# A change to a kernel

A Trainium2 kernel in raw Bass. Each change is traced through the code before it is run; then its result is given, and at the end why.

## The inputs

From the reference program:

~~~python
kernel_name = 'mk_seq_postln_d1_jaxref_r4_386a6e'
_drawn_inputs = setup_inputs
def setup_inputs(seed: int=0):
    np.random.seed(seed)
    _w = jnp.asarray
    def _L0_attn_setup():
        import jax, jax.numpy as jnp
        import numpy as np
        B, N, D = (2, 1024, 512)
        H, DH, W = (8, 128, 128)
        SCALE = 8.0
        def _l2norm(t):
            return t / jnp.maximum(jnp.linalg.norm(t, axis=-1, keepdims=True), 1e-12)
        key = jax.random.key(seed)
        ks = jax.random.split(key, 5)
        return {'x': jax.random.normal(ks[0], (B, N, D), jnp.float32), 'Wq': jax.random.normal(ks[1], (H * DH, D), jnp.float32) * 0.02, 'Wkv': jax.random.normal(ks[2], (2 * H * DH, D), jnp.float32) * 0.02, 'q_scale': jnp.ones((DH,), jnp.float32), 'k_scale': jnp.ones((DH,), jnp.float32), 'Wg': jax.random.normal(ks[3], (H, D), jnp.float32) * 0.02, 'bg': jnp.zeros((H,), jnp.float32), 'Wo': jax.random.normal(ks[4], (D, H * DH), jnp.float32) * 0.02}
    _L0_attn_in = _L0_attn_setup()
    def _L0_ffn_setup():
        import jax, jax.numpy as jnp
        import numpy as np
        B, S, DIM = (2, 512, 512)
        INTER = 256
        E = 8
        K = 2
        N_SHARED = 1
        ROUTE_SCALE = 1.0
        key = jax.random.key(seed)
        ks = jax.random.split(key, 8)
        s_in = 1.0 / np.sqrt(DIM)
        s_hid = 1.0 / np.sqrt(INTER)
        return {'x': jax.random.normal(ks[0], (B, S, DIM), dtype=jnp.float32), 'gate_w': jax.random.normal(ks[1], (E, DIM), dtype=jnp.float32) * s_in, 'w1': jax.random.normal(ks[2], (E, INTER, DIM), dtype=jnp.float32) * s_in, 'w2': jax.random.normal(ks[3], (E, DIM, INTER), dtype=jnp.float32) * s_hid, 'w3': jax.random.normal(ks[4], (E, INTER, DIM), dtype=jnp.float32) * s_in, 'ws1': jax.random.normal(ks[5], (N_SHARED * INTER, DIM), dtype=jnp.float32) * s_in, 'ws2': jax.random.normal(ks[6], (DIM, N_SHARED * INTER), dtype=jnp.float32) * s_hid, 'ws3': jax.random.normal(ks[7], (N_SHARED * INTER, DIM), dtype=jnp.float32) * s_in}
    _L0_ffn_in = _L0_ffn_setup()
    _d = {'L0_attn_x': _L0_attn_in['x'], 'L0_attn_Wq': _L0_attn_in['Wq'], 'L0_attn_Wkv': _L0_attn_in['Wkv'], 'L0_attn_q_scale': _L0_attn_in['q_scale'], 'L0_attn_k_scale': _L0_attn_in['k_scale'], 'L0_attn_Wg': _L0_attn_in['Wg'], 'L0_attn_bg': _L0_attn_in['bg'], 'L0_attn_Wo': _L0_attn_in['Wo'], 'L0_ffn_gate_w': _L0_ffn_in['gate_w'], 'L0_ffn_w1': _L0_ffn_in['w1'], 'L0_ffn_w2': _L0_ffn_in['w2'], 'L0_ffn_w3': _L0_ffn_in['w3'], 'L0_ffn_ws1': _L0_ffn_in['ws1'], 'L0_ffn_ws2': _L0_ffn_in['ws2'], 'L0_ffn_ws3': _L0_ffn_in['ws3']}
    _x0 = _d['L0_attn_x']
    _d['L0_attn_x'] = jax.random.normal(jax.random.fold_in(jax.random.key(seed), 1), (4, 1024, 512), dtype=_x0.dtype)
    del _x0
    return _d
def setup_inputs(seed=0):
    import zlib
    import numpy as np
    out = dict(_drawn_inputs(seed))
    spreads = {'L0_attn_q_scale': (1.0, 0.6), 'L0_attn_k_scale': (1.0, 0.6), 'L0_attn_bg': (0.0, 0.8)}
    factors = {'L0_attn_Wq': 2.705, 'L0_attn_Wg': 5.837}
    for name, (base, spread) in spreads.items():
        noise = np.random.default_rng([zlib.crc32(name.encode()), seed]).standard_normal(out[name].shape)
        drawn = base * np.exp(spread * noise) if base else spread * noise
        out[name] = jnp.asarray(drawn.astype(out[name].dtype))
    for name, factor in factors.items():
        out[name] = (out[name] * factor).astype(out[name].dtype)
    return out
~~~

## The kernel

This version passes the check below. Parts that the changes do not touch are left out, as marked.

~~~python
from contextlib import ExitStack
import concourse.bass as bass
from concourse import mybir
ALU = mybir.AluOpType
ACT = mybir.ActivationFunctionType
F32 = mybir.dt.float32
F32R = mybir.dt.float32r
U32 = mybir.dt.uint32
I32 = mybir.dt.int32
AX_X = mybir.AxisListType.X
P = 128
D = 512
DC = D // P
H = 8
T = 4096
NT = T // P
BLOCKS = 8
E = 8
I = 256
IC = I // P
EPS = 1e-5
BIG = 1e38
GRP = 512
HPG = GRP // P
NX = (2 * T + E * (P - 1)) // P
NX += NX % 2
# ... lines 27 to 32 stand in the diff
    slot_d = nc.dram_tensor("slot_d", [NX * P, 2], F32, kind="Internal").ap()
    eo_d = nc.dram_tensor("eo_d", [2 * T + NX * P, D], F32, kind="Internal").ap()
    z_d = nc.dram_tensor("z_d", [T, D], F32, kind="Internal").ap()
    with ExitStack() as ctx:
        def sem(name):
            return ctx.enter_context(nc.semaphore(name))
        def sbuf(stack, name, shape, dt=F32):
            return stack.enter_context(nc.sbuf_tensor(name, shape, dt))
        bank = [ctx.enter_context(nc.psum_tensor(f"bank{i}", [P, GRP], F32)) for i in range(8)]
        psA, psS, psT, psO, psY = bank[0:2], bank[2:4], bank[4:6], bank[6], bank[7]
        ident = sbuf(ctx, "ident", [P, P])
        logits = sbuf(ctx, "logits", [P, NT, 2 * E])
        rstd = sbuf(ctx, "rstd", [P, 1])
        nhalf = sbuf(ctx, "nhalf", [P, HPG])
        bn6 = sbuf(ctx, "bn6", [P, 6])
        mv = sbuf(ctx, "mv", [P, 2])
        vareps = sbuf(ctx, "vareps", [P, 1])
        rec = sbuf(ctx, "rec", [P, NT, 2, 2])
        slot_u = sbuf(ctx, "slot_u", [P, 2, NT], U32)
        idx_u = sbuf(ctx, "idx_u", [P, NX], U32)
        dst_u = sbuf(ctx, "dst_u", [P, NX], U32)
        slot_f = sbuf(ctx, "slot_f", [P, 2, NX])
# ... lines 55 to 69 stand in the diff
        prevm = sbuf(sa, "prevm", [P, P])
        flag = sbuf(sa, "flag", [P, NT // 2])
        mask = sbuf(sa, "mask", [P, 2, 2, P])
        xt = sbuf(sa, "xt", [P, 2, DC, P])
        xh = sbuf(sa, "xh", [P, 2, DC, P], F32R)
        xl = sbuf(sa, "xl", [P, 2, DC, P], F32R)
        xr = sbuf(sa, "xr", [P, 2, D])
        sq = sbuf(sa, "sq", [P, GRP])
        ssum = sbuf(sa, "ssum", [P, HPG])
        ssmax = sbuf(sa, "ssmax", [P, HPG])
        rnorm = sbuf(sa, "rnorm", [P, HPG])
        qkn = sbuf(sa, "qkn", [P, 4, GRP])
        qT = sbuf(sa, "qT", [P, H, P])
        kT = sbuf(sa, "kT", [P, 2, H, P])
        vv = sbuf(sa, "vv", [P, 2, H, P])
        pp = sbuf(sa, "pp", [P, H, 2 * P])
# ... lines 86 to 92 stand in the diff
        gs = sbuf(sa, "gs", [P, H])
        pT = sbuf(sa, "pT", [P, HPG, 2 * P])
        oh = sbuf(sa, "oh", [P, H, P], F32R)
        ol = sbuf(sa, "ol", [P, H, P], F32R)
        x2h = sbuf(sa, "x2h", [P, DC, P], F32R)
        x2l = sbuf(sa, "x2l", [P, DC, P], F32R)
        stage = [pp[:, :, :].rearrange("p h (a c) -> p (h a c)", c=GRP // 2).rearrange("p (c n) -> p c n", n=GRP),
                 kT[:, :, :, :].rearrange("p s h d -> p (s h d)").rearrange("p (c n) -> p c n", n=GRP)]
        stage += [passing[:, i, :, :] for i in range(4)]
        sa.close()
        sb = ExitStack()
        s3 = ExitStack()
# ... lines 105 to 126 left out
        sbuf(s1, "to_the_last_two_experts", [P, ((E - 2) * IC * GRP * 4 - used) // 4])
        fs = sbuf(s1, "fs", [P, DC, GRP])
        s1.close()
        w2e = sbuf(sb, "w2e", [P, E, IC, GRP])
        sh13h = sbuf(sb, "sh13h", [P, DC, GRP], F32R)
        sh13l = sbuf(sb, "sh13l", [P, DC, GRP], F32R)
        sh2 = sbuf(sb, "sh2", [P, IC, GRP])
        bx = sbuf(sb, "bx", [P, 2, D])
        bh = sbuf(sb, "bh", [P, 2, DC, P], F32R)
        bl = sbuf(sb, "bl", [P, 2, DC, P], F32R)
# ... lines 137 to 145 left out
        w13h = sbuf(sb, "w13h", [P, E, DC, GRP], F32R)
        w13l = sbuf(sb, "w13l", [P, E, DC, GRP], F32R)
# ... lines 148 to 153 left out
        w_in = [sem(f"w_in{i}") for i in range(6)]
        w_hi = sem("w_hi")
        w_lo = sem("w_lo")
        wg_split = sem("wg_split")
        qks_s = sem("qks_s")
        xt_in = [sem(f"xt_in{i}") for i in range(2)]
        xr_in = [sem(f"xr_in{i}") for i in range(2)]
        x_hi = sem("x_hi")
        x_lo = sem("x_lo")
        proj = sem("proj")
        sq_s = sem("sq_s")
        ss_s = sem("ss_s")
# ... lines 166 to 172 stand in the diff
        tr_s = sem("tr_s")
        trev = sem("trev")
        sim_s = sem("sim_s")
        mask_s = sem("mask_s")
        masked = sem("masked")
        nmx_s = sem("nmx_s")
        exp_s = sem("exp_s")
        gden_s = sem("gden_s")
        gs_s = sem("gs_s")
        pn_s = sem("pn_s")
        pt_s = sem("pt_s")
        ptev = sem("ptev")
# ... lines 185 to 188 left out
        res_s = sem("res_s")
# ... lines 190 to 233 left out
        wres_s = sem("wres_s")
        eo_out = [sem(f"eo_out{i}") for i in range(2)]
        exo_out = [sem(f"exo_out{i}") for i in range(2)]
        g_in = [sem(f"g_in{i}") for i in range(2)]
        z_in = [sem(f"z_in{i}") for i in range(2)]
        y_s = sem("y_s")
        fbn = sem("fbn")
        fmv = sem("fmv")
        fve = sem("fve")
        frs = sem("frs")
        fnm = sem("fnm")
        o_s = sem("o_s")
# ... lines 246 to 253 stand in the diff
            return 7 * s + PROJ.index(name) + 1
        NW = 8
        def in_steps(eng, step):
            for s in range(4):
                step(s, s % 2)
            with eng.Fori(2, NT // 2) as i:
                step(2 * i, 0, middle=True)
                step(2 * i + 1, 1, middle=True)
            step(NT, 0)
            step(NT + 1, 1)
            step(NT + 2, 0)
        def settled(eng):
# ... lines 266 to 309 left out
        def _(sp):
            sp.dma_start(xt[:, 0, :, :], xT[:, 0:P].rearrange("(c p) n -> p c n", p=P)).then_inc(xt_in[0], 16)
            for n in range(NW):
                if n >= 6:
                    sp.wait_ge(w_lo, n - 5)
                if n < 6:
                    c0 = [0, H * P, GRP, H * P + GRP, 2 * H * P, 2 * H * P + GRP][n]
                    src = wqkvT[:, c0:c0 + GRP].rearrange("(c p) n -> p c n", p=P)
                else:
                    src = woT[(n - 6) * HPG * P:(n - 5) * HPG * P, :].rearrange("(c p) n -> p c n", p=P)
                sp.dma_start(stage[n % 6], src).then_inc(w_in[n % 6], 16)
            def weights(e, n, part):
# ... lines 322 to 324 left out
                c = slice(part * DC // 2, (part + 1) * DC // 2)
# ... lines 326 to 334 left out
            def step(s, par, middle=False):
                proj_on, attn_on, out_on, route_on = stages(s, middle)
                if not middle and s == NT:
                    sp.wait_ge(proj, 7 * NT)
# ... lines 339 to 354 left out
                if out_on:
# ... lines 356 to 359 left out
                if proj_on:
# ... lines 361 to 437 left out
        def _(pool):
            def split_x(s, par, first=False):
                pool.wait_ge(xt_in[par], 8 * (s - par) + 16)
                if not first:
                    pool.wait_ge(proj, 7 * (s - 1))
                settled(pool)
                pool.tensor_copy(xh[:, par, :, :], xt[:, par, :, :]).then_inc(x_hi, 1)
                pool.wait_ge(x_hi, s + 1)
                pool.tensor_tensor(xl[:, par, :, :], xt[:, par, :, :], xh[:, par, :, :].bitcast(F32), ALU.subtract)\
# ... lines 447 to 473 left out
            def routing_constants():
                pool.wait_ge(proj, 7 * NT)
# ... lines 476 to 491 left out
            def normalise(u, g):
                pool.wait_ge(gs_s, 2 * u + g + 1)
                pool.wait_ge(exp_s, 2 * u + g + 1)
                pool.tensor_tensor(pp[:, g * HPG:(g + 1) * HPG, :], pp[:, g * HPG:(g + 1) * HPG, :],
                                   gs[:, g * HPG:(g + 1) * HPG].unsqueeze(2).to_broadcast([P, HPG, 2 * P]),
                                   ALU.mult).then_inc(pn_s, 1)
            def step(s, par, middle=False):
                proj_on, attn_on, out_on, route_on = stages(s, middle)
                if proj_on:
                    power(4 * s, first=(not middle and s == 0))
                if attn_on:
                    normalise(s - 1, 0)
                if out_on:
                    pool.wait_ge(ve_s, s - 1)
                    pool.tensor_tensor(rstd[:, :], vareps[:, :], nhalf[:, 0:1], ALU.pow).then_inc(rstd_s, 1)
                if proj_on:
                    power(4 * s + 1)
                    power(4 * s + 2)
                if attn_on:
                    normalise(s - 1, 1)
                if proj_on:
# ... lines 513 to 555 left out
            def step(q, q0, half):
                if q0 % 2 and q0 < 2 * POOL_SPLITS:
# ... lines 558 to 560 left out
                    pool.tensor_tensor(w13l[:, e, :, :].rearrange("p a c n -> p (a c) n"), fs[:, :, :],
                                       w13h[:, e, :, :].rearrange("p a c n -> p (a c) n").bitcast(F32),
                                       ALU.subtract).then_inc(f_lo, 1)
# ... lines 564 to 577 left out
        def _(act):
            act.dma_start(wgs[:, 0, :, :], wgT.rearrange("(c p) n -> p c n", p=P)).then_inc(wg_in, 16)
            act.dma_start(wgs[:, 1, :, :], gateT.rearrange("(c p) n -> p c n", p=P)).then_inc(wg_in, 16)
            act.dma_start(bgb[:, :], bg.partition_broadcast(P)).then_inc(small_in, 16)
            act.dma_start(qks[:, :], qs.rearrange("(p a) -> p a", a=1)).then_inc(small_in, 16)
            act.dma_start(ksc[:, :], ks.rearrange("(p a) -> p a", a=1)).then_inc(small_in, 16)
            def weight_high(n):
                act.wait_ge(w_in[n % 6], 16 * (n // 6 + 1))
                if n < 6:
                    c0 = QKV_COLS[W_LOADS[n]]
                    dst = wh[:, :, c0:c0 + GRP]
                else:
                    act.wait_ge(w_lo, 6)
                    dst = woh[:, (n - 6) * HPG:(n - 5) * HPG, :]
# ... lines 592 to 598 stand in the diff
                act.activation(dst, fs[:, :, :], ACT.Copy).then_inc(f_hi, 1)
            def split_b(q, q0):
                par = q0 % 2
                act.wait_ge(tx_s, q + 1)
                if q0 >= 2:
                    act.wait_ge(h_s, q - 1)
                act.activation(bh[:, par, :, :], bank[par][:, :], ACT.Copy).then_inc(bx_hi, 1)
            def squares(s, j, n, first=False):
                act.wait_ge(proj, projected(s, PROJ_QK[j]))
                if not first:
                    act.wait_ge(ss_s, n)
                act.activation(sq[:, :], psA[j % 2][:, :], ACT.Square).then_inc(sq_s, 1)
            def heads_T(u, g, par, middle):
# ... lines 612 to 614 left out
                act.activation(qT[:, g * HPG:(g + 1) * HPG, :], psT[0][:, :], ACT.Copy, scale=qks[:, 0:1])\
# ... lines 616 to 619 left out
                act.activation(kT[:, par, g * HPG:(g + 1) * HPG, :], psT[1][:, :], ACT.Copy).then_inc(trev, 1)
            def exps(u, g):
                act.wait_ge(nmx_s, 2 * u + g + 1)
                for h in range(g * HPG, (g + 1) * HPG):
                    ins = act.activation(pp[:, h, :], pp[:, h, :], ACT.Exp, bias=nmx[:, h:h + 1],
                                         accum_out=esum[:, h:h + 1])
                ins.then_inc(exp_s, 1)
            def p_T(u, g, first):
                for b in range(2):
                    act.wait_ge(pt_s, 4 * u + 2 * g + b + 1)
                    if b == 0 and not first:
                        act.wait_ge(pv_s, 2 * u + g)
                    act.activation(pT[:, 2 * b:2 * b + 2, :], psT[b][:, :], ACT.Copy).then_inc(ptev, 1)
            def o_high(u, g, first):
                act.wait_ge(pv_s, 2 * u + g + 1)
                if not first:
                    act.wait_ge(wo_s, u)
                act.activation(oh[:, g * HPG:(g + 1) * HPG, :], psO[:, :], ACT.Copy).then_inc(o_hi, 1)
            def v_copy(s, g, par, wait):
# ... lines 639 to 646 stand in the diff
                first = not middle and s == 0
                u_first = not middle and s == 1
                if proj_on:
                    squares(s, 0, 4 * s, first=first)
                if first:
                    for n in (2, 3, 4):
                        weight_high(n)
                        squares(0, n - 1, n - 1)
                    for n in (5, 6, 7):
                        weight_high(n)
                    v_copy(0, 0, 0, False)
# ... lines 658 to 663 stand in the diff
                    squares(s, 1, 4 * s + 1)
                    squares(s, 2, 4 * s + 2)
                if attn_on:
                    exps(u, 1)
                if proj_on and not first:
                    squares(s, 3, 4 * s + 3)
                if attn_on:
                    p_T(u, 0, u_first)
                    o_high(u, 0, u_first)
                if proj_on and not first:
                    v_copy(s, 0, par, attn_on)
                if attn_on:
                    p_T(u, 1, False)
                    o_high(u, 1, u_first)
                if not middle and s == NT:
                    split_w(sh13h[:, :, :], 0)
                    split_b(0, 0)
                if out_on:
                    act.wait_ge(x2t_s, w + 1)
                    if middle or w >= 1:
                        act.wait_ge(lg_s, w)
# ... lines 685 to 694 stand in the diff
            act.activation(wide_t[1][:, :, :], wide_t[0][:, :, :], ACT.Exp).then_inc(rt_exp, 1)
            def combine(c, c0):
                if 2 <= c0 <= PAIRS + 1:
                    b = c0 % 2
                    act.wait_ge(fnm, c - 1)
                    for k in range(2):
                        if c0 >= 3:
                            act.wait_ge(o_out[k], 16 * (c - 2))
                        act.activation(oo[:, k, :], z_of(c - 2, c0 - 2)[:, k, :], ACT.Identity, bias=nm2[:, b, k:k + 1],
                                       scale=rs2[:, b, k:k + 1]).then_inc(o_s, 1)
            def step(q, q0, half):
                par = q0 % 2
                if q0 + 1 < NQ:
                    split_b(q + 1, q0 + 1)
                if q0 >= 1:
# ... lines 710 to 712 left out
                    act.activation(gT[:, 1 - par, :, :], bank[4 + 1 - par][:, 0:I], ACT.Copy).then_inc(gt_s, 1)
# ... lines 714 to 718 left out
                if q0 >= 1 and kind(q0 - 1) == "ex":
                    act.wait_ge(eo_s, q)
                    act.wait_ge(*stored(q - 3, q0 - 3))
                    act.activation(eo[:, 1 - par, :], bank[6 + 1 - par][:, :], ACT.Copy,
                                   scale=slot_w[:, bass.ds(row(q - 1, q0 - 1), 1)]).then_inc(wres_s, 1)
# ... lines 724 to 731 left out
        def _(pe):
            def turn_tokens(q, q0):
# ... lines 734 to 738 left out
                for c in range(DC):
                    mm = pe.transpose(bank[par][:, c * P:(c + 1) * P], bx[:, par, c * P:(c + 1) * P], ident[:, :])
                mm.then_inc(tx_s, 1)
# ... lines 742 to 745 left out
            def hidden(q, q0):
# ... lines 747 to 759 left out
                for c in range(DC):
                    for k, (a, b) in enumerate(((bh, hi), (bh, lo), (bl, hi))):
                        mm = pe.matmul(bank[2 + par][:, :], a[:, par, c, :], b[:, c, :], start=(c == 0 and k == 0),
                                       stop=(c == DC - 1 and k == 2))
                mm.then_inc(h_s, 1)
            def turn_g(q, q0):
# ... lines 766 to 769 left out
                for m in range(IC):
                    mm = pe.transpose(bank[4 + par][:, m * P:(m + 1) * P], gg[:, par, m * P:(m + 1) * P], ident[:, :])
                mm.then_inc(tg_s, 1)
            def expert_out(q, q0):
# ... lines 774 to 782 left out
                    pe.wait_ge(w2_in, 16 * E)
                if kind(q0) == "ex":
                    w2 = w2e[:, bass.ds(expert_at(row(q, q0)), 1), :, :].rearrange("p a c n -> p (a c) n")
                else:
                    w2 = sh2[:, :, :]
                for m in range(IC):
                    mm = pe.matmul(bank[6 + par][:, :], gT[:, par, m, :], w2[:, m, :], start=(m == 0), stop=(m == IC - 1))
                mm.then_inc(eo_s, 1)
            def count_choices():
                pe.wait_ge(b_const, 7)
                pe.wait_ge(rt, M_STEP)
                for n, sums in enumerate((tri, ones)):
# ... lines 795 to 832 stand in the diff
                if wait_read:
                    pe.wait_ge(v_s, 2 * NT)
                    pe.wait_ge(lg_read, v)
# ... lines 836 to 842 stand in the diff
                for b in range(2):
                    pe.wait_ge(scaled, 4 * u + 2 * g + b + 1)
                    if g == 1:
                        pe.wait_ge(trev, 4 * u + b + 1)
                    elif b == 0 and first is None:
                        pe.wait_ge(x2_lo, u - 1)
                        pe.wait_ge(ptev, 4 * u)
                    elif not first:
                        pe.wait_ge(ptev, 4 * u)
                    for h in range(HPG):
                        mm = pe.transpose(psT[b][:, h * P:(h + 1) * P], qkn[:, 2 * g + b, h * P:(h + 1) * P],
                                          ident[:, :])
                    mm.then_inc(tr_s, 1)
            def scores(u, g, first):
# ... lines 857 to 859 left out
                for b in range(2):
                    if not (first and g == 0):
                        pe.wait_ge(masked, 8 * u + 4 * (g - 1) + 2 * b + 2)
                    for hh in range(2):
                        h = g * HPG + 2 * b + hh
                        mm = pe.matmul(psS[b][:, hh * 2 * P:(hh + 1) * 2 * P], qT[:, h, :], kT[:, :, h, :],
                                       start=True, stop=True)
                    mm.then_inc(sim_s, 1)
            def turn_p(u, g):
                pe.wait_ge(pn_s, 2 * u + g + 1)
                for b in range(2):
# ... lines 871 to 874 left out
                    for hh in range(2):
                        for k in range(2):
                            mm = pe.transpose(psT[b][:, (2 * hh + k) * P:(2 * hh + k + 1) * P],
                                              pp[:, g * HPG + 2 * b + hh, k * P:(k + 1) * P], ident[:, :])
                    mm.then_inc(pt_s, 1)
            def values(u, g, first):
                pe.wait_ge(ptev, 4 * u + 2 * g + 2)
                pe.wait_ge(v_s, 2 * u + g + 1)
                if not (first and g == 0):
                    pe.wait_ge(o_lo, 2 * u + g)
                for hh in range(HPG):
                    for k in range(2):
# ... lines 887 to 898 stand in the diff
                                       stop=(h == H - 1 and k == 2))
                mm.then_inc(wo_s, 1)
            def turn_x2(w, par):
                pe.wait_ge(x2_s, w + 1)
                for c in range(DC):
                    mm = pe.transpose(psT[0][:, c * P:(c + 1) * P], xr[:, par, c * P:(c + 1) * P], ident[:, :])
                mm.then_inc(x2t_s, 1)
            def step(s, par, middle=False):
                proj_on, attn_on, out_on, route_on = stages(s, middle)
                u, w = s - 1, s - 2
                first = not middle and s == 0
                u_first = not middle and s == 1
                w_first = not middle and s == 2
                if not middle and s == NT + 1:
                    pe.wait_ge(v_s, 2 * NT)
                    turn_tokens(0, 0)
                if u_first:
                    pe.wait_ge(consts, 11)
                if proj_on:
# ... lines 918 to 931 stand in the diff
                if attn_on:
                    turn_qk(u, 1, u_first)
                if proj_on:
                    project(s, "k0", par, first, route_on)
                if attn_on:
                    scores(u, 1, u_first)
                if proj_on:
                    project(s, "q1", par, first)
                    project(s, "k1", par, first)
                if attn_on:
                    turn_p(u, 0)
                if proj_on:
                    project(s, "v0", par, first)
                if attn_on:
                    values(u, 0, u_first)
# ... lines 947 to 952 stand in the diff
                    if attn_on:
                        pe.wait_ge(ptev, 4 * u + 4)
                    turn_x2(w, par)
            in_steps(pe, step)
            pe.wait_ge(lg_read, NT)
            def step(q, q0, half):
                if q0 == S1 - 3:
                    pe.wait_ge(tok_in, 16)
                    pe.wait_ge(gt_s, S1 - 4)
                    for n in range(2):
                        pe.transpose(bank[SLOT_BANK][:, I + n * NX:I + (n + 1) * NX], slot_t[:, :, n], ident[0:NX, 0:NX])\
# ... lines 964 to 974 left out
            tile_steps(pe, step)
        @block.vector
        def _(dve):
            dve.memset(vv[:, 1, :, :], 0.0).then_inc(kv_clear, 1)
            def weight_low(n):
                dve.wait_ge(w_hi, n + 1)
                if n < 6:
                    c0 = QKV_COLS[W_LOADS[n]]
                    hi, lo = wh[:, :, c0:c0 + GRP], wl[:, :, c0:c0 + GRP]
                else:
                    hi, lo = (q[:, (n - 6) * HPG:(n - 5) * HPG, :] for q in (woh, wol))
# ... lines 986 to 992 stand in the diff
            dve.scalar_tensor_tensor(out=qks[:, :], in0=qks[:, :], scalar=8.0, in1=ksc[:, :],
                                     op0=ALU.mult, op1=ALU.mult).then_inc(qks_s, 1)
            def split_w(dst, hi, n):
                dve.wait_ge(f_hi, n + 1)
                dve.tensor_tensor(dst, fs[:, :, :], hi.bitcast(F32), ALU.subtract).then_inc(f_lo, 1)
            def split_b(q, q0):
                par = q0 % 2
                dve.wait_ge(bx_hi, q + 1)
                dve.tensor_tensor(bl[:, par, :, :].rearrange("p c n -> p (c n)"), bank[par][:, :],
                                  bh[:, par, :, :].rearrange("p c n -> p (c n)").bitcast(F32), ALU.subtract)\
                   .then_inc(bx_lo, 1)
            def sums(s, j, first=False):
# ... lines 1005 to 1008 left out
                dve.tensor_reduce(ssum[:, :], sq[:, :].rearrange("p (h d) -> p h d", d=P), AX_X, ALU.add)\
# ... lines 1010 to 1014 left out
            def scale(s, j, attn_on):
                n = 4 * s + j
                dve.wait_ge(rn_s, n + 1)
                if attn_on:
                    dve.wait_ge(tr_s, 4 * (s - 1) + j + 1)
                dve.tensor_tensor(qkn[:, j, :].rearrange("p (h d) -> p h d", d=P),
                                  psA[j % 2][:, :].rearrange("p (h d) -> p h d", d=P),
                                  rnorm[:, :].unsqueeze(2).to_broadcast([P, HPG, P]), ALU.mult).then_inc(scaled, 1)
            def mask_max(u, g, upar, first):
                for b in range(2):
# ... lines 1025 to 1029 left out
                    for hh in range(2):
                        h = g * HPG + 2 * b + hh
                        dve.tensor_tensor_reduce(
                            pp[:, h, :], psS[b][:, hh * 2 * P:(hh + 1) * 2 * P],
                            mask[:, upar, :, :].rearrange("p k j -> p (k j)"), 1.0, -3e38, ALU.add, ALU.max,
                            mx[:, h:h + 1]).then_inc(masked, 1)
                dve.wait_ge(masked, 8 * u + 4 * g + 4)
                dve.tensor_scalar(nmx[:, g * HPG:(g + 1) * HPG], mx[:, g * HPG:(g + 1) * HPG], -1.0, None, ALU.mult)\
                   .then_inc(nmx_s, 1)
            def gate_scale(u, g, first):
                c = slice(g * HPG, (g + 1) * HPG)
                dve.wait_ge(exp_s, 2 * u + g + 1)
                if g == 0:
                    dve.wait_ge(ez_s, u + 1)
                dve.scalar_tensor_tensor(out=gden[:, c], in0=ez[:, c], scalar=1.0, in1=esum[:, c],
                                         op0=ALU.add, op1=ALU.mult).then_inc(gden_s, 1)
                dve.wait_ge(gden_s, 2 * u + g + 1)
                if not first:
                    dve.wait_ge(pn_s, 2 * (u - 1) + g + 1)
                dve.reciprocal(gs[:, c], gden[:, c]).then_inc(gs_s, 1)
            def o_low(u, g):
                dve.wait_ge(o_hi, 2 * u + g + 1)
                dve.tensor_tensor(ol[:, g * HPG:(g + 1) * HPG, :].rearrange("p h d -> p (h d)"), psO[:, :],
# ... lines 1053 to 1067 stand in the diff
                    weight_low(j + 2)
# ... lines 1069 to 1074 stand in the diff
            def layernorm_stats(src, n, bn, m, v, prev):
                dve.bn_stats(bn6[:, :], src).then_inc(bn, 1)
                dve.wait_ge(bn, n + 1)
                settled(dve)
                dve.bn_aggr(mv[:, :], bn6[:, :]).then_inc(m, 1)
                dve.wait_ge(m, n + 1)
                if prev:
                    dve.wait_ge(prev, n)
                dve.tensor_scalar(vareps[:, :], mv[:, 1:2], EPS, None, ALU.add).then_inc(v, 1)
            def step(s, par, middle=False):
                proj_on, attn_on, out_on, route_on = stages(s, middle)
                u, w = s - 1, s - 2
                first = not middle and s == 0
                u_first = not middle and s == 1
                w_first = not middle and s == 2
                if first:
                    first_tile()
                    return
                if proj_on:
                    sums(s, 0)
                    scale(s, 0, attn_on)
                if route_on:
# ... lines 1097 to 1104 stand in the diff
                if out_on:
                    dve.wait_ge(wo_s, w + 1)
                    dve.wait_ge(xr_in[par], 8 * (w - par) + 16)
                    dve.tensor_tensor(xr[:, par, :], psY[:, :], xr[:, par, :], ALU.add).then_inc(res_s, 1)
                    dve.wait_ge(res_s, w + 1)
                    layernorm_stats(xr[:, par, :], w, bn_s, mv_s, ve_s, None if w_first else rstd_s)
                    dve.wait_ge(rstd_s, w + 1)
                    dve.tensor_scalar(xr[:, par, :], xr[:, par, :], mv[:, 0:1], rstd[:, 0:1], ALU.subtract, ALU.mult)\
                       .then_inc(x2_s, 1)
                if proj_on:
                    sums(s, 1)
                if attn_on:
                    mask_max(u, 1, 1 - par, u_first)
                if proj_on:
                    scale(s, 1, attn_on)
                    sums(s, 2)
                    scale(s, 2, attn_on)
                if attn_on:
                    gate_scale(u, 1, u_first)
                if proj_on:
                    sums(s, 3)
                    scale(s, 3, attn_on)
                if attn_on:
                    o_low(u, 0)
                    o_low(u, 1)
                if out_on:
                    dve.wait_ge(x2_hi, w + 1)
                    if not w_first:
                        dve.wait_ge(lg_s, w)
# ... lines 1134 to 1139 stand in the diff
            in_steps_dve(dve, step, mask, prevm, flag, masked, mask_s)
            phase_a_over(dve)
            dve.wait_ge(b_const, 7)
            shifted, scores_e, left, first_e, second_e, both_e, work = (w[:, :, :] for w in wide_t)
            wide = [P, NT, E]
            route_step = [0]
            def chained(ins):
                route_step[0] += 1
                ins.then_inc(rt, 1)
                dve.wait_ge(rt, route_step[0])
            def per_tile(ap):
                return ap.unsqueeze(2).to_broadcast(wide)
            chained(dve.tensor_tensor(shifted, logits[:, :, 0:E], logits[:, :, E:2 * E], ALU.add))
            chained(dve.tensor_reduce(r_m[:, :], shifted, AX_X, ALU.max))
            chained(dve.tensor_tensor(shifted, shifted, per_tile(r_m[:, :]), ALU.subtract))
            dve.wait_ge(rt_exp, 1)
            chained(dve.tensor_reduce(r_m[:, :], scores_e, AX_X, ALU.add))
# ... lines 1157 to 1159 left out
            for k, chosen in enumerate((first_e, second_e)):
# ... lines 1161 to 1165 left out
                if k == 0:
                    chained(dve.scalar_tensor_tensor(out=left, in0=chosen, scalar=-2.0, in1=scores_e,
                                                     op0=ALU.mult, op1=ALU.add))
            chained(dve.tensor_tensor(both_e, first_e, second_e, ALU.add))
            assert route_step[0] == M_STEP
            for k, chosen in enumerate((first_e, second_e)):
                chained(dve.tensor_tensor(work, scores_e, chosen, ALU.mult))
                chained(dve.tensor_reduce(rec[:, :, k, 1], work, AX_X, ALU.add))
# ... lines 1174 to 1176 left out
            def count_runs():
# ... lines 1178 to 1181 left out
                chained(dve.tensor_tensor_scan(flat(inc), flat(carry), flat(tot), 0.0, ALU.mult, ALU.add))
                chained(dve.tensor_tensor(tot[:, :, :], inc[:, :, :], tot[:, :, :], ALU.subtract))
            def place_runs():
                chained(dve.tensor_scalar(small_i[:, 0, :], inc[:, :, NT - 1], float(P - 1), None, ALU.add))
                chained(dve.tensor_scalar(small_i[:, 1, :], small_i[:, 0, :], 7, None, ALU.arith_shift_right))
                chained(dve.tensor_copy(small[:, 0, :], small_i[:, 1, :]))
                chained(dve.tensor_tensor_scan(small[:, 1, :], ones[:, 0:E], small[:, 0, :], 0.0, ALU.mult, ALU.add))
                chained(dve.tensor_tensor(small[:, 2, :], small[:, 1, :], small[:, 0, :], ALU.subtract))
                chained(dve.tensor_scalar(small[:, 3, :], small[:, 2, :], float(P), None, ALU.mult))
            def place_tokens():
                chained(dve.tensor_tensor(work, before, tot[:, :, :].rearrange("p e t -> p t e"), ALU.add))
                chained(dve.tensor_tensor(work, work, small[:, 3, :].unsqueeze(1).to_broadcast(wide), ALU.add))
                for k, chosen in enumerate((first_e, second_e)):
                    chained(dve.tensor_tensor(left, work, chosen, ALU.mult))
                    chained(dve.tensor_reduce(r_m[:, :], left, AX_X, ALU.add))
                    chained(dve.tensor_copy(slot_u[:, k, :], r_m[:, :]))
            def place_experts():
# ... lines 1199 to 1201 left out
                chained(dve.tensor_reduce(slot_f[:, 0, :], jx[:, :, :], AX_X, ALU.add))
                chained(dve.tensor_scalar(expert_of[:, :], slot_f[:, 0, :], float(E - 1), None, ALU.min))
                dve.sem_inc(slots_s, 1)
            def slot_contents():
# ... lines 1206 to 1210 left out
                chained(dve.tensor_tensor(slot_f[:, 0, :], slot_f[:, 0, :], slot_f[:, 1, :], ALU.subtract))
                chained(dve.tensor_scalar(idx_u[:, :], slot_f[:, 0, :], float(T - 1), None, ALU.min))
                dve.sem_inc(idx_s, 1)
            def total(c, c0):
                b = c0 % 2
                dve.wait_ge(g_in[b], 16 * (c - b) + 32)
                dve.tensor_tensor(ga[:, b, :, :], ga[:, b, :, :], gb[:, b, :, :], ALU.add).then_inc(y_s, 1)
# ... lines 1218 to 1223 left out
                dve.tensor_tensor(z, z, ga[:, b, :, :], ALU.add).then_inc(y_s, 1)
# ... lines 1225 to 1236 left out
                dve.tensor_scalar(ve2[:, :], mv2[:, b, :, 1], EPS, None, ALU.add).then_inc(fve, 1)
# ... lines 1238 to 1249 left out
            def step(q, q0, half):
# ... lines 1251 to 1267 left out
                if q0 >= 1 and kind(q0 - 1) == "sh":
# ... lines 1269 to 1278 left out
                    dve.tensor_tensor(on, bank[6 + 1 - par][:, :].unsqueeze(1), on, ALU.add).then_inc(res_s2, 1)
# ... lines 1280 to 1288 left out
def in_steps_dve(dve, step, mask, prevm, flag, masked, mask_s):
    def set_mask(s, i, first=False):
        if not first:
            dve.wait_ge(masked, 8 * (s - 1))
        dve.tensor_scalar(mask[:, 0, 1, :], prevm[:, :], flag[:, bass.ds(i, 1)], None, ALU.add).then_inc(mask_s, 1)
# ... lines 1294 to 1339 left out
~~~

## The check

Each version is built for the chip and then run in the instruction-level simulator with its race detector on. The run must end, and the outputs must be finite and agree with the reference within bounds. A version can fail by a data race, a semaphore race, a deadlock, NaN or inf, wrong values, a read of memory that it has not written, or a refusal by the build. The simulator fills memory that was never written with NaN and refuses most reads of bytes that still belong to an earlier tile.

## Change 1, to the kernel above

~~~diff
--- before.py
+++ after.py
@@ -27,6 +27,7 @@
 S1 = 22
 POOL_SPLITS = 2
 NQ = NX + NT
+NCOL = 3 * H * P + H
 NSC = 2 * NT
 def block_kernel(nc, x, xT, wqkvT, woT, wgT, bg, qs, ks, gateT, w13T, w2T, out):
     x2_d = nc.dram_tensor("x2_d", [T, D], F32, kind="Internal").ap()
@@ -55,15 +56,15 @@
         slot_w = sbuf(ctx, "slot_w", [P, NX])
         expert_of = sbuf(ctx, "expert_of", [P, NX], I32)
         sa = ExitStack()
-        wh = sbuf(sa, "wh", [P, DC, 3 * H * P], F32R)
-        wl = sbuf(sa, "wl", [P, DC, 3 * H * P], F32R)
+        wh = sbuf(sa, "wh", [P, DC, NCOL], F32R)
+        wl = sbuf(sa, "wl", [P, DC, NCOL], F32R)
         sw = ExitStack()
         passing = sbuf(sw, "passing", [P, 4, DC, GRP])
         sw.close()
         woh = sbuf(sa, "woh", [P, H, D], F32R)
         wol = sbuf(sa, "wol", [P, H, D], F32R)
         wgs = sbuf(sa, "wgs", [P, 2, DC, E])
-        wgp = sbuf(sa, "wgp", [P, 2, DC, 2, E], F32R)
+        wgp = sbuf(sa, "wgp", [P, DC, 2, E], F32R)
         bgb = sbuf(sa, "bgb", [P, H])
         qks = sbuf(sa, "qks", [P, 1])
         ksc = sbuf(sa, "ksc", [P, 1])
@@ -86,7 +87,6 @@
         mx = sbuf(sa, "mx", [P, H])
         nmx = sbuf(sa, "nmx", [P, H])
         esum = sbuf(sa, "esum", [P, H])
-        zt8 = sbuf(sa, "zt8", [P, H])
         zb = sbuf(sa, "zb", [P, H])
         ez = sbuf(sa, "ez", [P, H])
         gden = sbuf(sa, "gden", [P, H])
@@ -166,7 +166,6 @@
         ssmax_s = sem("ssmax_s")
         rn_s = sem("rn_s")
         scaled = sem("scaled")
-        z_half = sem("z_half")
         z_read = sem("z_read")
         ez_s = sem("ez_s")
         v_s = sem("v_s")
@@ -246,8 +245,10 @@
         o_out = [sem(f"o_out{i}") for i in range(2)]
         turns = {e.engine: sem(f"turns{n}") for n, e in enumerate((nc.sync, nc.gpsimd, nc.vector, nc.tensor))}
         block = ctx.enter_context(nc.Block())
-        PROJ = ["q0", "z", "k0", "q1", "k1", "v0", "v1"]
-        QKV_COLS = {"q0": 0, "k0": H * P, "q1": GRP, "k1": H * P + GRP, "v0": 2 * H * P, "v1": 2 * H * P + GRP}
+        PROJ = ["q0", "k0", "q1", "k1", "v0", "v1", "v2"]
+        QKV_COLS = {"q0": 0, "k0": H * P, "q1": GRP, "k1": H * P + GRP, "v0": 2 * H * P, "v1": 2 * H * P + GRP,
+                    "v2": 2 * H * P + GRP + GRP // 2}
+        QKV_WIDTH = {"v1": GRP // 2, "v2": GRP // 2 + H}
         PROJ_QK = ["q0", "k0", "q1", "k1"]
         W_LOADS = ["q0", "k0", "q1", "k1", "v0", "v1"]
         def projected(s, name):
@@ -592,7 +593,8 @@
                 act.activation(dst, stage[n % 6], ACT.Copy).then_inc(w_hi, 1)
             weight_high(0)
             act.wait_ge(wg_in, 32)
-            act.activation(wgp[:, :, :, 0, :], wgs[:, :, :, :], ACT.Copy).then_inc(wg_split, 1)
+            act.activation(wh[:, :, 3 * H * P:NCOL], wgs[:, 0, :, :], ACT.Copy)
+            act.activation(wgp[:, :, 0, :], wgs[:, 1, :, :], ACT.Copy).then_inc(wg_split, 1)
             weight_high(1)
             def split_w(dst, n):
                 act.wait_ge(fs_in, 32 * n + 32)
@@ -639,8 +641,12 @@
                 act.wait_ge(proj, projected(s, f"v{g}"))
                 if wait:
                     act.wait_ge(pv_s, 2 * (s - 1) + g + 1)
-                act.activation(vv[:, par, g * HPG:(g + 1) * HPG, :], psA[g][:, :], ACT.Copy)\
-                   .then_inc(v_s, 1)
+                if g == 0:
+                    act.activation(vv[:, par, 0:HPG, :], psA[0][:, :], ACT.Copy).then_inc(v_s, 1)
+                    return
+                act.activation(vv[:, par, HPG:HPG + 2, :], psA[1][:, 0:GRP // 2], ACT.Copy)
+                act.wait_ge(proj, projected(s, "v2"))
+                act.activation(vv[:, par, HPG + 2:H, :], psY[:, 0:GRP // 2], ACT.Copy).then_inc(v_s, 1)
             def step(s, par, middle=False):
                 proj_on, attn_on, out_on, route_on = stages(s, middle)
                 u, w = s - 1, s - 2
@@ -658,6 +664,10 @@
                 if attn_on:
                     heads_T(u, 0, 1 - par, middle)
                 if attn_on:
+                    act.wait_ge(z_read, u + 1)
+                    if not u_first:
+                        act.wait_ge(gden_s, 2 * u)
+                    act.activation(ez[:, :], zb[:, :], ACT.Exp, scale=-1.0).then_inc(ez_s, 1)
                     exps(u, 0)
                     heads_T(u, 1, 1 - par, middle)
                 if proj_on and not first:
@@ -685,10 +695,6 @@
                     act.activation(x2h[:, :, :], psT[0][:, :], ACT.Copy).then_inc(x2_hi, 1)
                 if proj_on:
                     v_copy(s, 1, par, attn_on)
-                    act.wait_ge(z_read, s + 1)
-                    if attn_on:
-                        act.wait_ge(gden_s, 2 * s)
-                    act.activation(ez[:, :], zb[:, :], ACT.Exp, scale=-1.0).then_inc(ez_s, 1)
             in_steps(act, step)
             phase_a_over(act)
             act.wait_ge(rt, 3)
@@ -795,38 +801,34 @@
                     pe.matmul(bank[7][:, n * NT * E:(n + 1) * NT * E], sums[:, :],
                               wide_t[5][:, :, :].rearrange("p t e -> p (t e)"), start=True, stop=True)\
                       .then_inc(counts, 1)
-            def project(s, name, par, first, route_on=False):
-                b = psA[0 if name in ("q0", "q1", "v0") else 1]
+            def project(s, name, par, first, route_on=False, s_out=False):
+                b = psY if name == "v2" else psA[0 if name in ("q0", "q1", "v0") else 1]
+                n = QKV_WIDTH.get(name, GRP)
                 if name == "q0":
                     pe.wait_ge(x_lo, s + 1)
                     if not first:
                         pe.wait_ge(v_s, 2 * s - 1)
                 if name == "k0":
-                    pe.wait_ge(z_read, s + 1)
+                    if not first:
+                        pe.wait_ge(v_s, 2 * s)
                     if route_on:
                         pe.wait_ge(lg_read, s - 2)
                 if name in ("q1", "k1"):
                     pe.wait_ge(scaled, 4 * s + PROJ_QK.index(name) - 1)
                 if name in ("v0", "v1"):
                     pe.wait_ge(scaled, 4 * s + 3 + int(name[1]))
-                if first:
+                if name == "v2":
+                    if s_out:
+                        pe.wait_ge(res_s, s - 1)
+                    if first:
+                        pe.wait_ge(wg_split, 2)
+                if first and name != "v2":
                     pe.wait_ge(w_lo, W_LOADS.index(name) + 1)
-                cols = slice(QKV_COLS[name], QKV_COLS[name] + GRP)
+                cols = slice(QKV_COLS[name], QKV_COLS[name] + n)
                 for c in range(DC):
                     for k, (a, wt) in enumerate(((xh, wh), (xh, wl), (xl, wh))):
-                        mm = pe.matmul(b[:, :], a[:, par, c, :], wt[:, c, cols], start=(c == 0 and k == 0),
+                        mm = pe.matmul(b[:, 0:n], a[:, par, c, :], wt[:, c, cols], start=(c == 0 and k == 0),
                                        stop=(c == DC - 1 and k == 2))
-                mm.then_inc(proj, 1)
-            def gates(s, par, first):
-                if first:
-                    pe.wait_ge(wg_split, 2)
-                else:
-                    pe.wait_ge(v_s, 2 * s)
-                for c in range(DC):
-                    for k, a in enumerate((xh, xl)):
-                        mm = pe.matmul(psA[1][:, 0:2 * H], a[:, par, c, :],
-                                       wgp[:, 0, c, :, :].rearrange("p a e -> p (a e)"),
-                                       start=(c == 0 and k == 0), stop=(c == DC - 1 and k == 1))
                 mm.then_inc(proj, 1)
             def router(v, wait_read):
                 pe.wait_ge(x2_lo, v + 1)
@@ -836,7 +838,7 @@
                 for c in range(DC):
                     for k, a in enumerate((x2h, x2l)):
                         mm = pe.matmul(psA[1][:, 2 * E:4 * E], a[:, c, :],
-                                       wgp[:, 1, c, :, :].rearrange("p a e -> p (a e)"),
+                                       wgp[:, c, :, :].rearrange("p a e -> p (a e)"),
                                        start=(c == 0 and k == 0), stop=(c == DC - 1 and k == 1))
                 mm.then_inc(lg_s, 1)
             def turn_qk(u, g, first):
@@ -887,12 +889,15 @@
                         mm = pe.matmul(psO[:, hh * P:(hh + 1) * P], vv[:, k, g * HPG + hh, :],
                                        pT[:, hh, k * P:(k + 1) * P], start=(k == 0), stop=(k == 1))
                 mm.then_inc(pv_s, 1)
-            def project_out(w, first):
+            def project_out(w, first, gated):
                 pe.wait_ge(o_lo, 2 * w + 2)
                 if not first:
                     pe.wait_ge(res_s, w)
                 else:
                     pe.wait_ge(w_lo, NW)
+                if gated:
+                    pe.wait_ge(z_read, w + 2)
+                    pe.wait_ge(v_s, 2 * w + 4)
                 for h in range(H):
                     for k, (a, b) in enumerate(((oh, woh), (oh, wol), (ol, woh))):
                         mm = pe.matmul(psY[:, :], a[:, h, :], b[:, h, :], start=(h == 0 and k == 0),
@@ -918,14 +923,14 @@
                     project(s, "q0", par, first)
                 if attn_on:
                     turn_qk(u, 0, None if (middle or s >= 3) else u_first)
-                if proj_on:
-                    gates(s, par, first)
                 if route_on:
+                    if proj_on:
+                        pe.wait_ge(v_s, 2 * s)
                     router(s - 3, not proj_on)
                 if attn_on:
                     scores(u, 0, u_first)
                 if out_on:
-                    project_out(w, w_first)
+                    project_out(w, w_first, gated=(middle or w + 1 < NT))
                 if not middle and s == NT + 1:
                     pe.wait_ge(masked, 8 * NT)
                     hidden(0, 0)
@@ -947,6 +952,7 @@
                     turn_p(u, 1)
                 if proj_on:
                     project(s, "v1", par, first)
+                    project(s, "v2", par, first, s_out=out_on)
                 if attn_on:
                     values(u, 1, u_first)
                 if out_on:
@@ -986,7 +992,9 @@
                 dve.tensor_tensor(lo, stage[n % 6], hi.bitcast(F32), ALU.subtract).then_inc(w_lo, 1)
             weight_low(0)
             dve.wait_ge(wg_split, 1)
-            dve.tensor_tensor(wgp[:, :, :, 1, :], wgs[:, :, :, :], wgp[:, :, :, 0, :].bitcast(F32), ALU.subtract)\
+            dve.tensor_tensor(wl[:, :, 3 * H * P:NCOL], wgs[:, 0, :, :], wh[:, :, 3 * H * P:NCOL].bitcast(F32),
+                              ALU.subtract)
+            dve.tensor_tensor(wgp[:, :, 1, :], wgs[:, 1, :, :], wgp[:, :, 0, :].bitcast(F32), ALU.subtract)\
                .then_inc(wg_split, 1)
             weight_low(1)
             dve.wait_ge(small_in, 48)
@@ -1053,15 +1061,12 @@
                                   oh[:, g * HPG:(g + 1) * HPG, :].rearrange("p h d -> p (h d)").bitcast(F32),
                                   ALU.subtract).then_inc(o_lo, 1)
             def add_gate(s, first=False):
-                dve.wait_ge(proj, projected(s, "z"))
+                dve.wait_ge(v_s, 2 * s + 2)
                 if not first:
                     dve.wait_ge(ez_s, s)
-                dve.tensor_tensor(zt8[:, :], psA[1][:, 0:H], bgb[:, :], ALU.add).then_inc(z_half, 1)
-                dve.wait_ge(z_half, s + 1)
-                dve.tensor_tensor(zb[:, :], psA[1][:, H:2 * H], zt8[:, :], ALU.add).then_inc(z_read, 1)
+                dve.tensor_tensor(zb[:, :], psY[:, GRP // 2:GRP // 2 + H], bgb[:, :], ALU.add).then_inc(z_read, 1)
             def first_tile():
                 sums(0, 0, True)
-                add_gate(0, True)
                 for j in range(4):
                     if j > 0:
                         sums(0, j)
@@ -1069,6 +1074,7 @@
                     scale(0, j, False)
                 weight_low(6)
                 weight_low(7)
+                add_gate(0, True)
                 dve.wait_ge(w_lo, NW)
                 dve.memset(kT[:, 1, :, :], 0.0).then_inc(kv_clear, 1)
                 dve.wait_ge(consts, 11)
@@ -1097,8 +1103,6 @@
                     dve.wait_ge(lg_s, s - 2)
                     dve.tensor_copy(logits[:, bass.ds(s - 3, 1), :], psA[1][:, 2 * E:4 * E].unsqueeze(1))\
                        .then_inc(lg_read, 1)
-                if proj_on:
-                    add_gate(s)
                 if attn_on:
                     mask_max(u, 0, 1 - par, u_first)
                     gate_scale(u, 0, u_first)
@@ -1134,6 +1138,8 @@
                     dve.tensor_tensor(x2l[:, :, :].rearrange("p c n -> p (c n)"), psT[0][:, :],
                                       x2h[:, :, :].rearrange("p c n -> p (c n)").bitcast(F32), ALU.subtract)\
                        .then_inc(x2_lo, 1)
+                if proj_on:
+                    add_gate(s)
                 if not middle and s == NT:
                     split_w(sh13l[:, :, :], sh13h[:, :, :], 0)
                     split_b(0, 0)
~~~

### Trace

1. Inventory.
- `NCOL = 3080`; `wh` and `wl` gain 8 columns; `wgp` becomes [P, DC, 2, E]; `zt8` and `z_half` go.
- `PROJ` loses "z" and gains "v2", so it still has 7 names. `QKV_COLS` and `QKV_WIDTH` give v1 256 columns and v2 264.
- ACT writes the gate's high part into `wh` and the router's into `wgp`. `v_copy(s, 1)` reads `psA[1]`, then `psY`. The `ez` exponential moves to the following step.
- PE: `gates` goes, v2 goes into `psY`, `k0` waits `v_s`, the router waits `v_s` in `step`, and `project_out` gains a `gated` wait.
- DVE: it writes `wl`'s gate part, and `add_gate` reads `psY[:, 256:264]` at the end of the step.

2. Columns and shapes. v2 starts at 2048 + 512 + 256 = 2816 and is 264 wide, so it ends at 3080 = `NCOL`. v1 covers 2560..2816. In `psY`, columns 0..255 are the last two V heads and 256..263 the gates. 264 fp32 is 1056 bytes, inside one 2 KiB bank. `wh[:, :, 3072:3080]` is [P, 4, 8], as is `wgs[:, 0, :, :]`. `wgp[:, c, :, :]` flattens to 16 columns, matching `psA[1][:, 16:32]`. The pieces fit.

3. Who writes the gate weights before v2 reads them? ACT waits `wg_in` 32, writes `wh`'s tail, then `wgp` with `wg_split` +1. DVE waits `wg_split` 1, writes `wl`'s tail, then `wgp`'s low part with +1. Each unmarked write sits just before a marked one on the same strict FIFO engine. PE waits `wg_split` 2 for the first v2, and v1 just before it waited `w_lo` 6, covering columns 2816..3071. DVE's marked write follows ACT's, so both halves are ready.

4. Start of phase A by hand. PE runs q0, k0, q1, k1, v0, v1, v2. k0 needs `w_lo` 2; q1 needs `scaled` 1 and `w_lo` 3. DVE in `first_tile` runs sums, scales and weight_low 2..5, then 6 and 7, then `add_gate(0, True)`, which waits `v_s` 2. ACT does weight_high 5, 6 and 7, then `v_copy(0, 0)` and `v_copy(0, 1)`. weight_high(6) needs `w_lo` 6, which DVE gives before `add_gate`. v2 needs nothing later from DVE. No cycle.

5. `project` indices: `projected(s, "q0")` is 7s+1, k0 7s+2, v1 7s+6, v2 7s+7. The pool's `7 * (s - 1)` and the `7 * NT` waits still mean whole tiles, since `mm.then_inc(proj, 1)` fires seven times per tile. No printed line asks for "z" any more.

6. `psA[1]`. It holds v1 until ACT copies it. k0 of step s waits `v_s` 2s, which includes `v_copy(s-1, 1)`, issued after the `psA[1]` copy on ACT. The router waits the same 2s when `proj_on`, otherwise `v_s` 2·NT through `wait_read`. k0 then waits `lg_read` s-2, so DVE has read the logits. The dropped `z_read` wait guarded a gate read no longer in this bank.

7. `psY`, middle trip s=6 (w=4). `project_out(4)` waits `z_read` 6 and `v_s` 12: `add_gate(5)` and both copies of tile 5 are done, so v2 of tile 5 may be overwritten. DVE adds `psY` into `xr` and gives `res_s` 5. v2 of tile 6 waits `res_s` s-1 = 5, so it comes after that read. ACT copies `psY[:, 0:256]`, `v_s` reaches 14, and `add_gate(6)` waits 14 before reading. Could ACT and DVE collide in this bank? The `v_s` wait separates them.

8. Step 1 has no `project_out`, and `s_out` is False. Can v2 of tile 1 overwrite gates of tile 0 that DVE has not read? ACT in step 1 waits `z_read` 1 before `exps(0, 0)`; `normalise(0, 0)` waits `exp_s` 1; `turn_p(0, 0)` on PE waits `pn_s` 1; and it precedes v2 in PE order. The V half is covered by k0's `v_s` 2. That chain closes it, although v2 itself carries no wait.

9. Last trips. At s=NT, w+1 = NT-1 < NT, so `project_out` is gated on `z_read` NT and `v_s` 2·NT, both reached. At s=NT+1, w+1 = NT, so it is ungated; the bank's last reader was the residual add, covered by `res_s` w. In the Fori, `middle or ...` avoids comparing a symbolic value. `count_choices` uses bank 7 far later, after `rt`.

10. `zb` and `ez`. `add_gate(s)` waits `ez_s` s: the exponential of tile s-1, issued in ACT's step s. ACT's exponential for u waits `z_read` u+1 and, after the first, `gden_s` 2u, so both `gate_scale` reads of `ez` for u-1 are finished. `gate_scale(u, 0)` waits `ez_s` u+1. There are NT increments on each side, and the last exponential runs at s=NT.

11. Cycle over a middle step? DVE's `add_gate(s)` waits ACT's `v_copy(s, 1)`, which stands behind ACT's `x2t_s` wait. That needs PE's `turn_x2`, after v2 and `values(u, 1)`. v2 needs `res_s`, given early in DVE's step. `values(u, 1)` needs `o_lo` 2u+1, from `o_low(u, 0)`, before `add_gate`. `turn_x2` needs `x2_s`, earlier still, and `ptev` from `p_T(u, 1)`, which ACT runs before its `x2t_s` wait. DVE's `x2l` needs `x2_hi`, before `v_copy(s, 1)`. The next step's `project_out` needs only the end of step s. The order is acyclic.

12. Numerics. The gate was x(hi+lo) with both x halves; now the xl·wl term alone is dropped, as in q, k and v. That product of two rounding residues is negligible. `start=True` on v2 clears `has_written` for the whole bank, which the Trainium skill's PSUM page states; no other group is open in `psY`, since `project_out` has stopped and been read.

13. Space and aliases. `wh` and `wl` add 128 bytes each, `wgp` loses 256 and `zt8` 32, so the total falls by 32. `woh` and `wol` move up 256 bytes, still exactly under `passing` (32 KiB). The router's part of `wgp` lands on its old addresses. Could phase B loads at steps NT and NT+1 touch the moved end of `wol`, formerly `wgs`? The printed early targets `fs`, `sh13h`, `sh13l`, `sh2`, `bx`, `bh` and `bl` lie in the first 64 KiB, inside `wh` and `wl`. Lines 137 to 145 and 339 to 354 are left out, so any early load higher up cannot be checked.

14. Operand rules. ACT and DVE read fp32 PSUM and write SBUF; `add_gate` has one PSUM input, `psY`, beside `bgb`, within the one-PSUM-input limit that the Trainium skill's PSUM page sets. Nothing new goes to GpSimd.

15. Weighing: no fault found. The riskiest access is v2's write into `psY`, shared with `project_out`. It is closed by `pe.wait_ge(res_s, s - 1)` and by `pe.wait_ge(z_read, w + 2)`, with step 1 closed by the `pn_s` chain. What remains is the unseen phase B loading over shifted addresses. The forecast is a pass.

Verdict before the run: it passes the check (chance of passing: 83 in 100).

### Result

The version passed the check. It also gave the right result on a Trainium2 chip.

## Why change 1 passed

A near version failed with a data race:

~~~text
PsumBankConflict: PSUM bank conflict (core 0): Activation READ(bank7) and the earlier DVE READ(bank7) both use PSUM bank 7, partitions 0-31, and nothing orders them: the earlier instruction is DVE instruction #25 and engine Activation is only synchronized with DVE instructions through #22.
Prior Instruction I-5625 : DVE TensorTensor wait:S[proj]>=7 out=[dt.float32@zb_set:[[8, 128], [1, 8]]] in=[dt.float32@bank7_set+256:[[512, 128], [1, 8]], dt.float32@bgb_set:[[8, 128], [1, 8]]] op=AluOpType.add  update:S[z_read]++1
[cut]
~~~

From that version to this one:

~~~diff
--- before.py
+++ after.py
@@ -665,4 +665,8 @@
                     heads_T(u, 0, 1 - par, middle)
                 if attn_on:
+                    act.wait_ge(z_read, u + 1)
+                    if not u_first:
+                        act.wait_ge(gden_s, 2 * u)
+                    act.activation(ez[:, :], zb[:, :], ACT.Exp, scale=-1.0).then_inc(ez_s, 1)
                     exps(u, 0)
                     heads_T(u, 1, 1 - par, middle)
@@ -692,8 +696,4 @@
                 if proj_on:
                     v_copy(s, 1, par, attn_on)
-                    act.wait_ge(z_read, s + 1)
-                    if attn_on:
-                        act.wait_ge(gden_s, 2 * s)
-                    act.activation(ez[:, :], zb[:, :], ACT.Exp, scale=-1.0).then_inc(ez_s, 1)
             in_steps(act, step)
             phase_a_over(act)
@@ -1062,5 +1062,5 @@
                                   ALU.subtract).then_inc(o_lo, 1)
             def add_gate(s, first=False):
-                dve.wait_ge(proj, projected(s, "v2"))
+                dve.wait_ge(v_s, 2 * s + 2)
                 if not first:
                     dve.wait_ge(ez_s, s)
@@ -1131,7 +1131,4 @@
                 if attn_on:
                     o_low(u, 0)
-                if proj_on:
-                    add_gate(s)
-                if attn_on:
                     o_low(u, 1)
                 if out_on:
@@ -1142,4 +1139,6 @@
                                       x2h[:, :, :].rearrange("p c n -> p (c n)").bitcast(F32), ALU.subtract)\
                        .then_inc(x2_lo, 1)
+                if proj_on:
+                    add_gate(s)
                 if not middle and s == NT:
                     split_w(sh13l[:, :, :], sh13h[:, :, :], 0)
~~~

The easiest place to break was the shared read of `psY` after "v2". ACT copies `psY[:, 0:GRP // 2]` into `vv`, while DVE's `add_gate` reads `psY[:, GRP // 2:GRP // 2 + H]`. The columns are disjoint, but both lie in bank 7 on the same partitions.

`dve.wait_ge(v_s, 2 * s + 2)` keeps it right. `v_s` rises twice per tile, and the second rise sits on the ACT copy out of `psY`, so DVE's gate read starts only after ACT's read has finished.

The near version waited `projected(s, "v2")`, which is 7 for tile 0. That orders DVE after the matmuls but not against ACT's copy. Its message shows exactly this: DVE TensorTensor I-5625 with `wait:S[proj]>=7`, reading `bank7_set+256` and writing `zb_set`, against an Activation READ of bank7. The Activation instruction is not named; it is likely the `psY` copy in `v_copy`.

The rule comes from the message, and the PSUM page agrees: two engines on one bank and quadrant collide, reads against reads included. The bank's next writers are also held: `project_out` by `z_read` and `v_s`, "v2" by `res_s` from step 2 on, and "v2" of tile 1, which carries no such wait, by the `pn_s` chain of the trace's step 8.

The trace in hindsight. The forecast was right. Step 7 decided it: it asked whether ACT and DVE could collide in the `psY` bank and closed that with the `v_s` wait, the very line the near version lacked. Step 15 ranked the write by "v2" as riskiest, while the near run failed on two reads. Step 13 leaned on left-out lines for phase B loads and for where its buffers start; the passing run shows no fault there in the simulator. The run also reached its end, which bears out the no-cycle argument of steps 4 and 11.

To carry over. When a change packs results for two engines into one PSUM bank and quadrant, check that the two reads are ordered against each other, not only that each follows the matmul; disjoint columns do not help.
